# A change to a kernel

A Trainium2 kernel in raw Bass. Each change is traced through the code before it is run; then its result is given, and at the end why.

## The inputs

The reference program's inputs, by name, type and shape:

~~~text
x: float32 [8, 128, 128]
ctx_768: float32 [8, 77, 96]
L0_xattn_q_w: float32 [128, 128]
L0_xattn_q_b: float32 [128]
L0_xattn_kv_w: float32 [96, 256]
L0_xattn_kv_b: float32 [256]
L0_xattn_proj_w: float32 [128, 128]
L0_xattn_proj_b: float32 [128]
L0_ffn_norm_scale: float32 [128]
L0_ffn_wg: float32 [128, 16]
L0_ffn_bg: float32 [16]
L0_ffn_w1: float32 [16, 128, 256]
L0_ffn_b1: float32 [16, 256]
L0_ffn_w2: float32 [16, 128, 128]
L0_ffn_b2: float32 [16, 128]
L1_xattn_Wq: float32 [128, 1024]
L1_xattn_Wk: float32 [96, 1024]
L1_xattn_Wv: float32 [96, 1024]
L1_xattn_Wo: float32 [1024, 128]
L1_xattn_bo: float32 [128]
L1_ffn_Wr: float32 [128, 8]
L1_ffn_br: float32 [8]
L1_ffn_W1: float32 [8, 128, 512]
L1_ffn_b1: float32 [8, 512]
L1_ffn_W2: float32 [8, 512, 128]
L1_ffn_b2: float32 [8, 128]
~~~

## The kernel

This version passes the check below. Parts that the changes do not touch are left out, as marked.

~~~python
from contextlib import ExitStack
import numpy as np
import concourse.bass as bass
from concourse import mybir
ALU = mybir.AluOpType
ACT = mybir.ActivationFunctionType
F32 = mybir.dt.float32
I32 = mybir.dt.int32
U32 = mybir.dt.uint32
AX_X = mybir.AxisListType.X
B = 8
T = 128
D = 128
M = 77
DC = 96
NH = 16
HD = (8, 64)
NG = 4
GH = NH // NG
GM = GH * M
E = (16, 8)
TOPK = (4, 1)
CAND = 8
REGION = CAND + 1
TILES = (48, 16)
FF = (128, 512)
WCOL = (2 * 128 + 128 + 2, 512 + 512 + 4)
EPS = 1e-5
# ... lines 29 to 36 stand in the diff
C_ONE = C_LT + 128
C_IOTA = C_ONE + 128
C_HEAD = C_IOTA + 48
C_RB = C_HEAD + 4
C_PL = C_RB + 16
C_PL_W = 3 + 16
C_NH = C_PL + 2 * C_PL_W
C_ALL = C_NH + 1
def shape_constants():
    c = np.zeros((128, C_ALL), np.float32)
    p = np.arange(128)
    c[:, C_ID:C_ID + 128] = np.eye(128)
    c[:, C_LT:C_LT + 128] = p[:, None] < p[None, :]
    c[:, C_ONE:C_ONE + 128] = 1
    c[:, C_IOTA:C_IOTA + 48] = np.arange(48)
    c[:, C_HEAD:C_HEAD + 4] = (p[:, None] % 32) // 8 == np.arange(4)[None, :]
    c[:, C_RB:C_RB + 16] = np.arange(16) * REGION * 128
    for layer in range(2):
# ... lines 55 to 62 left out
def plan_banks():
    job, count = {}, {}
    def use(bank, *what):
        count[bank] = count.get(bank, 0) + 1
        job[(bank, *what)] = count[bank]
# ... lines 68 to 71 left out
    for n in range(2):
        use(f"S{n}", "xT0", n)
    for n in range(2):
        use(f"S{2 + n}", "q0", n)
    def scores(layer, b):
        for g in range(NG):
            use(f"S{g}", "scores", layer, b, g)
    def attention(layer):
        for b in range(B + 3):
# ... lines 81 to 90 left out
            if b < B:
                use("T0", "pT", layer, b, 0)
            if 0 <= b - 2 < B:
                use("M", "xnT", layer, b - 2)
            if b < B:
                use("T1", "pT", layer, b, 1)
            if 0 <= b - 1 < B:
                use("O" if layer else "M", "proj", layer, b - 1)
            if b < B:
                use("O", "pv", layer, b, 0)
                use("T0", "pT", layer, b, 2)
            if 0 <= b - 2 < B:
                use("M", "logits", layer, b - 2)
            if b < B:
                if layer:
                    use("O", "pv", layer, b, 1)
                use("T1", "pT", layer, b, 3)
            if 0 <= b - 3 < B:
                use("M", "rank", layer, b - 3)
            if b + 1 < B:
                scores(layer, b + 1)
            if layer and b < B:
                use("M", "pv", layer, b, 2)
                use("O", "pv", layer, b, 3)
    def tables(layer):
        use("O", "count", layer)
        use("O", "pos", layer)
        use("O", "table", layer)
        use("M", "start", layer)
        for n in range(2):
            use(f"T{n}", "gT", layer, n)
# ... lines 122 to 130 stand in the diff
        use(f"S{n % 4}", "k1", n)
        if n == 7:
            tables(0)
    loop(0)
    for n in range(16):
        use(f"S{n % 4}", "v1", n)
    use("M", "xT", 0)
    use("M", "q", 0, 0)
    use("M", "q", 0, 1)
    scores(1, 0)
    attention(1)
# ... lines 142 to 148 stand in the diff
    rows = (REGION * E[0] + 1) * 128
    xs_dram = nc.dram_tensor("dispatched", [rows, D], F32, kind="Internal").ap()
    ys_dram = [nc.dram_tensor(f"expert_out{n}", [TILES[n] * 128, D], F32, kind="Internal").ap() for n in range(2)]
    with ExitStack() as ctx:
        def sb(name, shape, dt=F32):
            return ctx.enter_context(nc.sbuf_tensor(name, shape, dt))
        def sem(name):
            return ctx.enter_context(nc.semaphore(name))
        bank = {n: ctx.enter_context(nc.psum_tensor(f"bank_{n}", [128, 512], F32))
                for n in ("S0", "S1", "S2", "S3", "T0", "T1", "O", "M")}
        filled = {n: sem(f"filled_{n}") for n in bank}
        freed = {n: sem(f"freed_{n}") for n in bank}
        C = sb("C", [128, C_ALL])
        ident = C[:, C_ID:C_ID + 128]
        before = C[:, C_LT:C_LT + 128]
        ones = C[:, C_ONE:C_ONE + 128]
# ... lines 165 to 176 left out
        pw_sb = sb("pw_sb", [128, 128])
        pb_sb = sb("pb_sb", [128, 128])
        ns_sb = sb("ns_sb", [128, 128])
        wg_sb = sb("wg_sb", [128, 16])
        bg_sb = sb("bg_sb", [128, 16])
        b20_sb = sb("b20_sb", [16, 128])
        Wq_sb = sb("Wq_sb", [128, 1024])
        Wk_sb = sb("Wk_sb", [DC, 1024])
        Wv_sb = sb("Wv_sb", [DC, 1024])
        Wo_sb = sb("Wo_sb", [128, 8, 128])
        bo_sb = sb("bo_sb", [128, 128])
        Wr_sb = sb("Wr_sb", [128, 8])
        br_sb = sb("br_sb", [128, 8])
        b21_sb = sb("b21_sb", [8, 128])
        wr_l, br_l, b2_l = (wg_sb, Wr_sb), (bg_sb, br_sb), (b20_sb, b21_sb)
        QT0 = sb("QT0", [128, B * T])
# ... lines 193 to 199 stand in the diff
        scratch = sb("scratch", [128, 2 * NG * GM])
        P = scratch[:].rearrange("p (s g c) -> p s g c", s=2, g=NG)
        PT = sb("PT", [M, NG, GH * 128])
        negmax = sb("negmax", [128, NG, GH])
        recip = sb("recip", [128, NG, NH])
        OS = sb("OS", [128, NH * 64])
        OT = sb("OT", [128, 8, 128])
        XNT = sb("XNT", [128, 128])
        zeros = sb("zeros", [128, 128])
        st6 = sb("st6", [128, B, 6])
        mv = sb("mv", [128, B, 2])
        var_eps = sb("var_eps", [128, B])
        rstd = sb("rstd", [128, B])
        rms = sb("rms", [128, B])
        rrms = sb("rrms", [128, B])
        lg = sb("lg", [128, 16])
# ... lines 216 to 223 left out
        mask = sb("mask", [128, B, 16])
        mcum = sb("mcum", [128, B, 16])
        posm = sb("posm", [128, 16])
        prod = sb("prod", [128, 4, 16])
        slot_f = sb("slot_f", [128, B, 4])
        slot_u = sb("slot_u", [128, B, 4], U32)
        gfp = sb("gfp", [128, B, 4, 16])
        gf = sb("gf", [128, B, 16])
        mexp = sb("mexp", [128, 16, CAND])
        act_c = sb("act_c", [128, 1])
        act_bc = sb("act_bc", [128, 128])
        pos_c = sb("pos_c", [128, 1])
        ohj = sb("ohj", [128, 48])
        table = sb("table", [1, 96], I32)
        region_shift = sb("region_shift", [128, 16])
        red = sb("red", [128, B, 4])
# ... lines 240 to 248 stand in the diff
        hs = sb("hs", [128, 8, 128])
        h1 = (ha, hb)
        yo = sb("yo", [128, 8, 128])
        ld_x = [sem(f"ld_x{n}") for n in range(2)]
        ld_a = sem("ld_a")
        ld_b = sem("ld_b")
        ld_c = sem("ld_c")
        dve_step = sem("dve_step")
        pool_step = sem("pool_step")
        ones_v = sem("ones_v")
        zero_set = sem("zero_set")
        zeroed = [sem(f"zeroed{n}") for n in range(REGION)]
        xb_ready = sem("xb_ready")
        ln_stats = sem("ln_stats")
        ln_rstd = sem("ln_rstd")
        xa_ready = sem("xa_ready")
        exp_done = sem("exp_done")
        rt_stats = sem("rt_stats")
        rt_rstd = sem("rt_rstd")
        xn_ready = sem("xn_ready")
        vdif_ready = sem("vdif_ready")
        vexp_ready = sem("vexp_ready")
        mask_ready = sem("mask_ready")
        slot_ready = sem("slot_ready")
        scattered = [sem(f"scattered{n}") for n in range(2)]
        gf_ready = sem("gf_ready")
        mexp_ready = sem("mexp_ready")
        act_ready = sem("act_ready")
        ohj_ready = sem("ohj_ready")
        yslot_ready = sem("yslot_ready")
# ... lines 279 to 287 stand in the diff
        y_out = [[sem(f"y_out{n}_{half}") for half in range(2)] for n in range(2)]
        hu_ready = sem("hu_ready")
        out_done = sem("out_done")
        def J(b, *what):
            return job[(b, *what)]
        def obank(layer, what):
            return "O" if layer else "M"
        def pvbank(layer, g):
            return "M" if layer and g == 2 else "O"
        def pvjob(layer, b, g):
            bk = pvbank(layer, g)
            return bk, J(bk, "pv", layer, b, g if layer else 0)
        S_OFF = (0, B * NG)
# ... lines 301 to 338 stand in the diff
            for u in range(unit):
                engine.dma_start(wbuf[:, unit * q + u, :],
                                 wp[bass.ds(experts[u], 1), :, :].rearrange("e p n -> p (e n)"))\
                    .then_inc(w_in[layer][q], 16)
        block = ctx.enter_context(nc.Block())
        @block.sync
        def _(sp):
            xv = x.rearrange("b t d -> t b d")
            sp.dma_start(X[:, 0:4, :], xv[:, 0:4, :]).then_inc(ld_x[0], 16)
            sp.dma_start(X[:, 4:8, :], xv[:, 4:8, :]).then_inc(ld_x[1], 16)
            sp.dma_start(qw_sb[:], q_w).then_inc(ld_a, 16)
            sp.dma_start(qb_sb[:], q_b).then_inc(ld_a, 16)
            sp.dma_start(pb_sb[:], proj_b.partition_broadcast(128)).then_inc(ld_b, 16)
            sp.dma_start(pw_sb[:], proj_w).then_inc(ld_b, 16)
            sp.dma_start(ns_sb[:], norm_s.partition_broadcast(128)).then_inc(ld_b, 16)
            sp.dma_start(wg_sb[:], wg).then_inc(ld_b, 16)
            sp.dma_start(bg_sb[:], bg.partition_broadcast(128)).then_inc(ld_b, 16)
            sp.dma_start(b20_sb[:], b2_0).then_inc(ld_b, 16)
            sp.wait_ge(zero_set, 1)
            xz = xs_dram[0:REGION * E[0] * 128, :].rearrange("(e r p) d -> r p e d", r=REGION, p=128)
            for r in range(REGION):
                sp.dma_start(xz[r], zeros[:, None, :].to_broadcast([128, E[0], D])).then_inc(zeroed[r], 16)
            sp.dma_start(xs_dram[REGION * E[0] * 128:rows, :], zeros[:, :]).then_inc(zeroed[REGION - 1], 16)
            sp.dma_start(Wk_sb[:], Wk).then_inc(ld_c, 16)
            sp.dma_start(Wv_sb[:], Wv).then_inc(ld_c, 16)
            sp.dma_start(Wq_sb[:], Wq).then_inc(ld_c, 16)
            sp.dma_start(Wo_sb[:], Wo).then_inc(ld_c, 16)
            sp.dma_start(bo_sb[:], bo.partition_broadcast(128)).then_inc(ld_c, 16)
            sp.dma_start(Wr_sb[:], Wr).then_inc(ld_c, 16)
            sp.dma_start(br_sb[:], br.partition_broadcast(128)).then_inc(ld_c, 16)
            sp.dma_start(b21_sb[:], b2_1).then_inc(ld_c, 16)
            for layer in range(2):
                sp.wait_ge(freed["O"], J("O", "table", layer))
                def step(i, p, first, last):
                    if layer == 0 and not last:
# ... lines 374 to 381 stand in the diff
            for n in range(2):
                for half in range(2):
                    sp.wait_ge(y_out[n][half], 16 * TURNS[n])
            sp.wait_ge(out_done, 16 * B)
        @block.gpsimd
        def _(pool):
            steps = [0]
            def link(ins):
                steps[0] += 1
                ins.then_inc(pool_step, 1)
# ... lines 392 to 398 stand in the diff
            pool.wait_ge(ld_a, LD_A)
            pool.wait_ge(ln_stats, 1)
            for b in range(B):
                ins = rsqrt_eps(rstd[:, b:b + 1], var_eps[:, b:b + 1], mv[:, b, 1:2], 1)
                ins.then_inc(ln_rstd, 1)
            pool.wait_ge(ld_b, LD_B)
            for b in range(B):
                nc.gpsimd.tensor_tensor(XB[:, b, :], X[:, b, :], pb_sb[:], ALU.add).then_inc(xb_ready, 1)
            def route_rstd(layer, b):
                pool.wait_ge(rt_stats, layer * B + b + 1)
                if layer == 0:
                    link(rsqrt_eps(rstd[:, b:b + 1], var_eps[:, b:b + 1], mv[:, b, 1:2], 1))
                    link(nc.gpsimd.tensor_scalar(rms[:, b:b + 1], mv[:, b, 1:2], rstd[:, b:b + 1], rstd[:, b:b + 1],
                                                 ALU.mult, ALU.mult))
                    rsqrt_eps(rrms[:, b:b + 1], var_eps[:, b:b + 1], rms[:, b:b + 1], 1).then_inc(rt_rstd, 1)
                else:
                    rsqrt_eps(rstd[:, b:b + 1], var_eps[:, b:b + 1], mv[:, b, 1:2], 1).then_inc(rt_rstd, 1)
            def scatter(layer, b):
# ... lines 417 to 419 left out
                for k in range(TOPK[layer]):
                    nc.gpsimd.indirect_dma_start(
                        out=xs_dram, out_offset=bass.IndirectOffsetOnAxis(ap=slot_u[:, b, k:k + 1], axis=0),
                        in_=XN[:, b, :], in_offset=None).then_inc(scattered[layer], 16)
            def gather(layer, b):
                if b >= 2:
                    pool.wait_ge(combined, layer * B + b - 1)
                for k in range(TOPK[layer]):
                    nc.gpsimd.indirect_dma_start(
                        out=G[:, b % 2, k, :], out_offset=None, in_=ys_dram[layer],
                        in_offset=bass.IndirectOffsetOnAxis(ap=yslot[:, b, k:k + 1], axis=0))\
                        .then_inc(gathered[b % 2], 16)
            def ln_pow(b):
                pool.wait_ge(ln_stats, b + 2)
                rsqrt_eps(rstd[:, b:b + 1], var_eps[:, b:b + 1], mv[:, b, 1:2], 1).then_inc(ln_rstd, 1)
            for b in range(B + 3):
                if 0 <= b - 1 < B:
                    route_rstd(0, b - 1)
                if 0 <= b - 3 < B:
# ... lines 439 to 452 stand in the diff
            pool.wait_ge(zeroed[REGION - 1], 32)
            expert_loop(pool, expert_steps(0), 0, 2)
# ... lines 455 to 460 stand in the diff
            gather(0, 2)
            ln_pow(1)
            for b in range(B + 3):
                if b + 3 < B:
                    gather(0, b + 3)
                if b + 2 < B:
                    ln_pow(b + 2)
                if 0 <= b - 1 < B:
                    route_rstd(1, b - 1)
                if 0 <= b - 3 < B:
                    scatter(1, b - 3)
            pool.wait_ge(freed["O"], J("O", "table", 1))
            pool.wait_ge(scattered[1], 16 * B * TOPK[1])
            expert_loop(pool, expert_steps(1), 1, 0)
            pool.wait_ge(yslot_ready, 2)
            for half in range(2):
                pool.wait_ge(y_out[1][half], 16 * TURNS[1])
            pool.wait_ge(combined, B)
            for b in range(B):
                gather(1, b)
        @block.scalar
        def _(act):
            act.dma_start(C[:], cst).then_inc(ld_a, 16)
            act.dma_start(ctx_sb[:], ctxT).then_inc(ld_a, 16)
            act.dma_start(kvw_sb[:], kv_w).then_inc(ld_a, 16)
            act.dma_start(kvb_sb[:], kv_b).then_inc(ld_a, 16)
            def copy_out(bk, n, dst, src, func=ACT.Copy, **kw):
# ... lines 488 to 494 stand in the diff
                         bank[bk][0:M, :].rearrange("p (b h d) -> p b h d", b=4, h=NH))
            copy_out("S0", J("S0", "xT0", 0), XT0[:, 0:512], bank["S0"][:])
            copy_out("S2", J("S2", "q0", 0), QT0[:, 0:512], bank["S2"][:], ACT.Identity, bias=qb_sb[:, 0:1])
            def exps(layer, b, g):
                act.wait_ge(freed[f"S{g}"], J(f"S{g}", "scores", layer, b, g))
                pg = P[:, b % 2, g, :]
                nc.scalar.activation(pg, pg, ACT.Exp, scale=float(HD[layer]) ** -0.5).then_inc(exp_done, 1)
            def pT_out(layer, b, g):
                if b > 0:
                    bk, n = pvjob(layer, b - 1, g)
                    act.wait_ge(filled[bk], n)
                elif layer:
                    bk, n = pvjob(0, B - 1, g)
                    act.wait_ge(filled[bk], n)
                bk = f"T{g % 2}"
# ... lines 510 to 514 left out
            def q_out(b, n):
                if b >= 2:
                    act.wait_ge(filled["S3"], J("S3", "scores", 1, b - 2, 3))
# ... lines 518 to 560 left out
                        exps(layer, b + 1, 2)
                        exps(layer, b + 1, 3)
            def gT_out(layer):
                for n in range(2):
                    bk = f"T{n}"
                    copy_out(bk, J(bk, "gT", layer, n), gfT[0:E[layer], 512 * n:512 * n + 512],
                             bank[bk][0:E[layer], :])
            attention(0)
            for n in range(16):
                bk = f"S{n % 4}"
                c, half = n // 2, n % 2
                copy_out(bk, J(bk, "k1", n), K1[:, c, 308 * half:308 * half + 308], bank[bk][:, 0:308])
                if n == 7:
                    gT_out(0)
            def expert_steps(layer):
                unit = UNIT[layer]
# ... lines 577 to 613 stand in the diff
            expert_loop(act, expert_steps(0), 0, LAG_Y[0])
            for n in range(16):
                bk = f"S{n % 4}"
                b, half = n // 2, n % 2
                copy_out(bk, J(bk, "v1", n), V1[:, b, 8 * half:8 * half + 8, 0:64],
                         bank[bk][0:M, :].rearrange("p (h d) -> p h d", h=8))
            xT_out(0)
            q_out(0, 0)
            q_out(0, 1)
            attention(1)
            gT_out(1)
            expert_loop(act, expert_steps(1), 1, LAG_Y[1])
            for b in range(B):
                act.wait_ge(combined, B + b + 1)
                act.dma_start(out[b], X[:, b, :]).then_inc(out_done, 16)
        @block.vector
        def _(dve):
            steps = [0]
# ... lines 632 to 654 left out
            dve.wait_ge(filled["S1"], J("S1", "xT0", 1))
            nc.vector.tensor_copy(XT0[:, 512:1024], bank["S1"][:]).then_inc(freed["S1"], 1)
            dve.wait_ge(filled["S3"], J("S3", "q0", 1))
            nc.vector.tensor_scalar(QT0[:, 512:1024], bank["S3"][:], qb_sb[:, 0:1], None, ALU.add)\
                .then_inc(freed["S3"], 1)
            def shift(layer, b, g):
                bk = f"S{g}"
# ... lines 662 to 664 left out
                tb = f"T{g % 2}"
                if b >= 2:
                    dve.wait_ge(filled[tb], J(tb, "pT", layer, b - 2, g))
                elif layer:
                    dve.wait_ge(filled[tb], J(tb, "pT", 0, B - 2 + b, g))
# ... lines 670 to 672 left out
            def pv_out(layer, b, g):
                bk, n = pvjob(layer, b, g)
                d = HD[layer]
                heads = GH if layer else NH
# ... lines 677 to 714 left out
                nc.vector.tensor_tensor(lg[:, 0:e], bank["M"][:, 0:e], br_l[layer][:, 0:e], ALU.add)\
# ... lines 716 to 739 left out
                nc.vector.tensor_tensor(posm[:, 0:e], bank["M"][:, 0:e], C[:, C_RB:C_RB + e], ALU.add)\
# ... lines 741 to 746 left out
            def combine(layer, b):
# ... lines 748 to 750 left out
                per = 16 * k
                total = per * (b // 2 + 1) + (16 * TOPK[0] * (B // 2) if layer else 0)
# ... lines 753 to 798 left out
            def tables(layer):
# ... lines 800 to 802 left out
                nt = TILES[layer]
# ... lines 804 to 812 left out
                dve.wait_ge(filled["O"], J("O", "count", layer))
                nc.vector.tensor_tensor(act_c[0:nc_, :], bank["O"][0:nc_, 0:1], C[0:nc_, o:o + 1], ALU.is_gt)\
                    .then_inc(freed["O"], 1)
                dve.wait_ge(freed["O"], J("O", "count", layer))
# ... lines 817 to 819 left out
                nc.vector.tensor_copy(pos_c[0:nc_, :], bank["O"][0:nc_, 0:1]).then_inc(freed["O"], 1)
# ... lines 821 to 823 left out
                dve.wait_ge(filled["O"], J("O", "table", layer))
                nc.vector.tensor_scalar(table[0:1, 0:nt], bank["O"][0:1, 0:nt], float(REGION * e), None, ALU.add)
                ins = nc.vector.tensor_copy(table[0:1, nt:2 * nt], bank["O"][0:1, nt:2 * nt])
                ins.then_inc(freed["O"], 1)
                dve.wait_ge(freed["O"], J("O", "table", layer))
                dve.wait_ge(filled["M"], J("M", "start", layer))
                nc.vector.tensor_tensor(region_shift[:, 0:e], bank["M"][:, 0:e], C[:, C_RB:C_RB + e], ALU.subtract)\
# ... lines 831 to 845 left out
                for b in range(B):
                    ins = nc.vector.tensor_reduce(gf[:, b, 0:e], gfp[:, b, 0:k, 0:e].rearrange("p k e -> p e k"),
                                                  AX_X, ALU.add)
                ins.then_inc(gf_ready, 1)
            def base(layer):
                if layer == 0:
                    link(nc.vector.tensor_tensor(XR[:], XR[:], XF[:], ALU.add))
                for n in range(2):
                    bk = f"T{n}"
                    dve.wait_ge(filled[bk], J(bk, "b2", layer, n))
                    xr = XR[:, 4 * n:4 * n + 4, :]
                    nc.vector.tensor_tensor(xr, bank[bk][:].rearrange("p (b d) -> p b d", b=4), xr, ALU.add)\
                        .then_inc(freed[bk], 1)
                dve.wait_ge(freed["T1"], J("T1", "b2", layer, 1))
            attention(0)
            tables(0)
# ... lines 862 to 877 stand in the diff
                                                        w0[:, wt, 384:385], LIMIT, ALU.add, ALU.min)
                                ins = nc.vector.tensor_scalar(hb[:, v, :], bank[hbk][:, 256 * u + 128:256 * u + 256],
                                                              w0[:, wt, 385:386], LIMIT + 1.0, ALU.add, ALU.min)
                        else:
                            for c in range(4):
# ... lines 883 to 898 stand in the diff
            dve.wait_ge(ld_c, LD_C)
            combine(0, 0)
            combine(0, 1)
            attn_norm(0)
            attn_norm(1)
            attention(1)
            tables(1)
            base(1)
            expert_loop(dve, expert_steps(1), 1, LAG_H)
            for b in range(B):
                combine(1, b)
        @block.tensor
        def _(pe):
            def use(bk, n):
                if n > 1:
                    pe.wait_ge(freed[bk], n - 1)
# ... lines 915 to 929 left out
            for n in range(2):
                bk = f"S{n}"
                o = use(bk, J(bk, "xT0", n))
                for c in range(4):
                    pe.wait_ge(xa_ready, 4 * n + c + 1)
                    ins = nc.tensor.transpose(o[:, 128 * c:128 * c + 128], XA[:, 4 * n + c, :], ident)
                ins.then_inc(filled[bk], 1)
            for n in range(2):
                bk = f"S{2 + n}"
                o = use(bk, J(bk, "q0", n))
                pe.wait_ge(freed[f"S{n}"], J(f"S{n}", "xT0", n))
                nc.tensor.matmul(o[:], qw_sb[:], XT0[:, 512 * n:512 * n + 512], start=True, stop=True)\
                    .then_inc(filled[bk], 1)
            def scores(layer, b):
                if layer == 0 and b == 0:
                    for n in range(2):
                        pe.wait_ge(freed[f"T{n}"], J(f"T{n}", "k0", n))
                        pe.wait_ge(freed[f"S{2 + n}"], J(f"S{2 + n}", "q0", n))
                for g in range(NG):
                    use(f"S{g}", J(f"S{g}", "scores", layer, b, g))
                if layer == 0:
                    for g in range(NG):
                        r = slice(32 * g, 32 * g + 32)
                        nc.tensor.matmul(bank[f"S{g}"][:, 0:GM], QT0[r, T * b:T * b + T],
                                         KX0[r, :, M * b:M * b + M], start=True, stop=True)\
                            .then_inc(filled[f"S{g}"], 1)
                else:
                    pe.wait_ge(freed["M"], J("M", "q", b, 1))
                    if b == 0:
                        for n in range(4):
                            pe.wait_ge(freed[f"S{n}"], J(f"S{n}", "k1", 12 + n))
                    for h in range(NH):
                        r = slice(64 * (h % 2), 64 * (h % 2) + 64)
                        bk = f"S{2 * (h // 8) + h % 2}"
                        j = (h // 2) % 4
                        ins = nc.tensor.matmul(bank[bk][:, M * j:M * j + M], QT1[r, b % 2, h // 2, :],
                                               K1[r, h // 2, M * b:M * b + M], start=True, stop=True)
                        if j == 3:
                            ins.then_inc(filled[bk], 1)
            def probsT(layer, b, g):
                bk = f"T{g % 2}"
                o = use(bk, J(bk, "pT", layer, b, g))
                pe.wait_ge(exp_done, S_OFF[layer] + NG * b + g + 1)
                for j in range(GH):
                    ins = nc.tensor.transpose(o[0:M, 128 * j:128 * j + 128], P[:, b % 2, g, M * j:M * j + M], ident)
                ins.then_inc(filled[bk], 1)
            def pv(layer, b, g):
                bk, n = pvjob(layer, b, g)
                if layer or g == 0:
                    use(bk, n)
                if layer == 0 and b == 0 and g == 0:
# ... lines 981 to 986 stand in the diff
                pe.wait_ge(freed[tb], J(tb, "pT", layer, b, g))
                d = HD[layer] + 1
                for j in range(GH):
                    h = 8 * (g // 2) + 2 * j + g % 2 if layer else GH * g + j
                    c = j if layer else h
                    v = (V0, V1)[layer]
                    ins = nc.tensor.matmul(bank[bk][:, d * c:d * c + d], PT[:, g, 128 * j:128 * j + 128],
                                           v[:, b, h, :], start=True, stop=True)
                if layer or g == NG - 1:
                    ins.then_inc(filled[bk], 1)
            def outT(layer, b, n):
                bk = obank(layer, "oT")
                o = use(bk, J(bk, "oT", layer, b, n))
                if layer:
                    if n == 0:
                        pe.wait_ge(freed["M"], J("M", "pv", 1, b, 2))
                        pe.wait_ge(freed["O"], J("O", "pv", 1, b, 3))
                    for c in range(4):
                        cc = 4 * n + c
                        ins = nc.tensor.transpose(o[:, 128 * c:128 * c + 128], OS[:, 128 * cc:128 * cc + 128], ident)
                else:
                    pe.wait_ge(freed["O"], J("O", "pv", 0, b, 0))
                    ins = nc.tensor.transpose(o[:, 0:128], OS[:, 0:128], ident)
# ... lines 1010 to 1022 left out
            def xnT(layer, b):
                o = use("M", J("M", "xnT", layer, b))
                pe.wait_ge(xn_ready, layer * B + b + 1)
                nc.tensor.transpose(o[:, 0:128], XN[:, b, :], ident).then_inc(filled["M"], 1)
# ... lines 1027 to 1029 left out
                nc.tensor.matmul(o[:, 0:e], XNT[:], wr_l[layer][:], start=True, stop=True).then_inc(filled["M"], 1)
# ... lines 1031 to 1038 left out
            def xT(b):
                o = use("M", J("M", "xT", b))
                pe.wait_ge(xa_ready, B + b + 1)
                nc.tensor.transpose(o[:, 0:128], XA[:, b, :], ident).then_inc(filled["M"], 1)
# ... lines 1043 to 1082 left out
            def tables(layer):
# ... lines 1084 to 1086 left out
                nt = TILES[layer]
                ps = use("O", J("O", "count", layer))
# ... lines 1089 to 1095 left out
                use("O", J("O", "table", layer))
# ... lines 1097 to 1103 left out
                for m in range(2):
                    ps = use(f"T{m}", J(f"T{m}", "gT", layer, m))
                    pe.wait_ge(gf_ready, layer + 1)
                    for c in range(4):
                        ins = nc.tensor.transpose(ps[0:e, 128 * c:128 * c + 128], gf[:, 4 * m + c, 0:e], ident)
# ... lines 1109 to 1114 left out
                                               b2_l[layer][:], start=True, stop=True)
                    ins.then_inc(filled[f"T{m}"], 1)
            scores(0, 0)
            attention(0)
            pe.wait_ge(ld_c, LD_C)
            for n in range(16):
                bk = f"S{n % 4}"
                c, half = n // 2, n % 2
                o = use(bk, J(bk, "k1", n))
                nc.tensor.matmul(o[:, 0:308], Wk_sb[:, 128 * c:128 * c + 128], ctx_sb[:, 308 * half:308 * half + 308],
                                 start=True, stop=True).then_inc(filled[bk], 1)
                if n == 7:
                    tables(0)
            def expert_steps(layer):
                unit = UNIT[layer]
                def step(i, p, first, last):
# ... lines 1131 to 1143 stand in the diff
                        pe.wait_ge(freed[tb], unit_use(tb, layer, i, d, q))
                        pe.wait_ge(freed[hbk], unit_use(hbk, layer, i, d, q) - 1)
                        pe.wait_ge(w_in[layer][q], 16 * unit * i + 16 * unit * (d + 1))
                        wbuf = (w0, w1)[layer]
                        for c in range(4):
                            u, half = (c // 2, c % 2) if layer == 0 else (0, c)
                            ins = nc.tensor.matmul(bank[hbk][:, 128 * c:128 * c + 128],
# ... lines 1151 to 1165 stand in the diff
                            for c in range(4):
                                ins = nc.tensor.matmul(bank[yb][:, 0:128], h1[q % 2][:, c, :],
                                                       w1[:, q, 512 + 128 * c:640 + 128 * c],
                                                       start=(c == 0), stop=(c == 3))
                        ins.then_inc(filled[yb], 1)
                return step
            expert_loop(pe, expert_steps(0), 0, LAG_Y[0])
            for n in range(16):
                bk = f"S{n % 4}"
                b, half = n // 2, n % 2
                o = use(bk, J(bk, "v1", n))
                nc.tensor.matmul(o[0:M, :], ctx_sb[:, M * b:M * b + M], Wv_sb[:, 512 * half:512 * half + 512],
                                 start=True, stop=True).then_inc(filled[bk], 1)
            xT(0)
            q(0, 0)
            q(0, 1)
# ... lines 1182 to 1184 left out
            expert_loop(pe, expert_steps(1), 1, LAG_Y[1])
# ... lines 1186 to 1188 left out
def kernel(x, ctx_768, L0_xattn_q_w, L0_xattn_q_b, L0_xattn_kv_w, L0_xattn_kv_b, L0_xattn_proj_w, L0_xattn_proj_b,
# ... lines 1190 to 1196 left out
    w1, b1 = a(L0_ffn_w1), a(L0_ffn_b1)
    pack0 = np.concatenate([w1[:, :, 0::2], w1[:, :, 1::2], a(L0_ffn_w2), b1[:, 0::2, None], b1[:, 1::2, None]], axis=2)
# ... lines 1199 to 1225 left out
    arrays = {k: np.ascontiguousarray(v) for k, v in arrays.items()}
    nc = bacc.Bacc("TRN2", target_bir_lowering=False, num_devices=1)
    aps = {k: nc.dram_tensor(f"{k}_dram", v.shape, mybir.dt.from_np(v.dtype), kind="ExternalInput").ap()
           for k, v in arrays.items()}
    out = nc.dram_tensor("out_dram", (B, T, D), F32, kind="ExternalOutput").ap()
    build(nc, out=out, **aps)
    r = run_bass_kernel_spmd(nc, [{f"{k}_dram": v for k, v in arrays.items()}], core_ids=[0])
    return r.results[0]["out_dram"]
~~~

## The check

Each version is built for the chip and then run in the instruction-level simulator with its race detector on. The run must end, and the outputs must be finite and agree with the reference within bounds. A version can fail by a data race, a semaphore race, a deadlock, NaN or inf, wrong values, a read of memory that it has not written, or a refusal by the build. The simulator fills memory that was never written with NaN and refuses most reads of bytes that still belong to an earlier tile.

## Change 1, to the kernel above

~~~diff
--- before.py
+++ after.py
@@ -29,8 +29,9 @@
 LIMIT = 7.0
 ALPHA = 1.702
 UNIT = (2, 1)
-DEPTH = 4
-TURNS = tuple(TILES[n] // (UNIT[n] * DEPTH) for n in range(2))
+DEPTH = (8, 4)
+RING = 4
+TURNS = tuple(TILES[n] // (UNIT[n] * DEPTH[n]) for n in range(2))
 LAG_H, LAG_HS, LAG_Y = 1, 2, (3, 2)
 C_ID = 0
 C_LT = C_ID + 128
@@ -122,9 +123,9 @@
         for n in range(2):
             use(f"T{n}", "b2", layer, n)
     def loop(layer):
-        for bank, per in LOOP_USES.items():
+        for bank, share in LOOP_SHARE.items():
             job[(bank, "loop", layer)] = count[bank]
-            count[bank] += per * TURNS[layer]
+            count[bank] += DEPTH[layer] // share * TURNS[layer]
     scores(0, 0)
     attention(0)
     for n in range(16):
@@ -142,7 +143,7 @@
     tables(1)
     loop(1)
     return job
-LOOP_USES = {"T0": 2, "T1": 2, "S0": 1, "S1": 1, "S2": 1, "S3": 1, "O": 2, "M": 2}
+LOOP_SHARE = {"T0": 2, "T1": 2, "S0": 4, "S1": 4, "S2": 4, "S3": 4, "O": 2, "M": 2}
 def build(nc, x, ctxT, cst, q_w, q_b, kv_w, kv_b, proj_w, proj_b, norm_s, wg, bg, wp0, b2_0,
           Wq, Wk, Wv, Wo, bo, Wr, br, wp1, b2_1, out):
     job = plan_banks()
@@ -193,7 +194,10 @@
         KX0 = sb("KX0", [128, GH, B * M])
         V0 = sb("V0", [M, B, NH, HD[0] + 1])
         K1 = sb("K1", [128, 8, B * M])
-        V1 = sb("V1", [M, B, NH, HD[1] + 1])
+        shared = sb("shared", [128, max([B * NH * (HD[1] + 1)] + [DEPTH[n] * UNIT[n] * WCOL[n] for n in range(2)])])
+        V1 = shared[0:M, 0:B * NH * (HD[1] + 1)].rearrange("p (b h d) -> p b h d", b=B, h=NH)
+        w0 = shared[:, 0:DEPTH[0] * UNIT[0] * WCOL[0]].rearrange("p (u c) -> p u c", c=WCOL[0])
+        w1 = shared[:, 0:DEPTH[1] * UNIT[1] * WCOL[1]].rearrange("p (u c) -> p u c", c=WCOL[1])
         XT1 = sb("XT1", [128, 128])
         QT1 = sb("QT1", [128, 2, 8, 128])
         XT0 = QT1[:, 0, :, :].rearrange("p c t -> p (c t)")
@@ -240,9 +244,6 @@
         yslot = sb("yslot", [128, B, 4], U32)
         gfT = sb("gfT", [16, B * 128])
         G = sb("G", [128, 2, 4, 128])
-        wring = sb("wring", [128, DEPTH * max(UNIT[n] * WCOL[n] for n in range(2))])
-        w0 = wring[:, 0:DEPTH * UNIT[0] * WCOL[0]].rearrange("p (u c) -> p u c", c=WCOL[0])
-        w1 = wring[:, 0:DEPTH * UNIT[1] * WCOL[1]].rearrange("p (u c) -> p u c", c=WCOL[1])
         xin = sb("xin", [128, 8, 128])
         xeT = sb("xeT", [128, 4, 128])
         ha, hb, th, hu = (scratch[:, 512 * n:512 * n + 512].rearrange("p (u t) -> p u t", u=4) for n in range(4))
@@ -279,9 +280,9 @@
         base_ready = sem("base_ready")
         gathered = [sem(f"gathered{n}") for n in range(2)]
         combined = sem("combined")
-        x_in = [[sem(f"x_in{n}_{q}") for q in range(DEPTH)] for n in range(2)]
-        w_in = [[sem(f"w_in{n}_{q}") for q in range(DEPTH)] for n in range(2)]
-        x_odd_in = [sem(f"x_odd_in{q}") for q in range(DEPTH)]
+        x_in = [[sem(f"x_in{n}_{q}") for q in range(RING)] for n in range(2)]
+        w_in = [[sem(f"w_in{n}_{q}") for q in range(DEPTH[n])] for n in range(2)]
+        x_odd_in = [sem(f"x_odd_in{q}") for q in range(RING)]
         bias_up = sem("bias_up")
         th_ready = sem("th_ready")
         hs_ready = sem("hs_ready")
@@ -301,38 +302,41 @@
         def tbank(q):
             return f"T{q % 2}"
         def hbank(q):
-            return f"S{q}"
+            return f"S{q % 4}"
         def ybank(q):
             return ("O", "M")[q % 2]
         def unit_use(bk, layer, i, d, q):
-            per = LOOP_USES[bk]
-            return i * per + (J(bk, "loop", layer) + per * d + (q // 2 if per == 2 else 0) + 1)
+            per = DEPTH[layer] // LOOP_SHARE[bk]
+            return i * per + (J(bk, "loop", layer) + per * d + q // LOOP_SHARE[bk] + 1)
+        def unit_count(layer, i, d, q, ring=1):
+            return i * (DEPTH[layer] // ring) + (DEPTH[layer] * d + q) // ring + 1
         def expert_loop(engine, step, layer, deepest):
-            for p in range(DEPTH):
+            for p in range(DEPTH[layer]):
                 step(0, p, True, False)
             with engine.Fori(1, TURNS[layer]) as i:
-                for p in range(DEPTH):
+                for p in range(DEPTH[layer]):
                     step(i, p, False, False)
             for p in range(deepest):
                 step(TURNS[layer], p, False, True)
-        def at(p, lag, first, last):
-            d, q = (p - lag) // DEPTH, (p - lag) % DEPTH
+        def at(layer, p, lag, first, last):
+            d, q = (p - lag) // DEPTH[layer], (p - lag) % DEPTH[layer]
             if first and d < 0 or last and d >= 0:
                 return None
             return d, q
         def load_tokens(engine, layer, i, p, u, first, signal):
             unit = UNIT[layer]
-            row = engine.value_load(table[0:1, bass.ds((i * DEPTH + p) * unit + u, 1)],
+            row = engine.value_load(table[0:1, bass.ds(i * (DEPTH[layer] * unit) + (p * unit + u), 1)],
                                     min_val=0, max_val=REGION * E[layer])
             row = engine.snap(row * 128)
-            if not first:
-                engine.wait_ge(filled[tbank(p)], unit_use(tbank(p), layer, i, -1, p))
-            engine.dma_start(xin[:, unit * p + u, :], xs_dram[bass.ds(row, 128), :]).then_inc(signal, 16)
+            before_it = at(layer, p, RING, first, False)
+            if before_it:
+                engine.wait_ge(filled[tbank(p)], unit_use(tbank(p), layer, i, *before_it))
+            engine.dma_start(xin[:, unit * (p % RING) + u, :], xs_dram[bass.ds(row, 128), :]).then_inc(signal, 16)
         def load_weights(engine, layer, i, d, q, first):
             unit = UNIT[layer]
             wp, wbuf = ((wp0, w0), (wp1, w1))[layer]
             experts = [engine.value_load(
-                table[0:1, bass.ds(i * (DEPTH * unit) + ((DEPTH * d + q) * unit + u + TILES[layer]), 1)],
+                table[0:1, bass.ds(i * (DEPTH[layer] * unit) + ((DEPTH[layer] * d + q) * unit + u + TILES[layer]), 1)],
                 min_val=0, max_val=E[layer] - 1) for u in range(unit)]
             if not first:
                 engine.wait_ge(filled[ybank(q)], unit_use(ybank(q), layer, i, d - 1, q))
@@ -374,8 +378,8 @@
                         if first and p == 0:
                             sp.wait_ge(scattered[0], 16 * B * TOPK[0])
                             sp.wait_ge(zeroed[REGION - 1], 32)
-                        load_tokens(sp, 0, i, p, 1, first, x_odd_in[p])
-                    where = at(p, 1, first, last)
+                        load_tokens(sp, 0, i, p, 1, first, x_odd_in[p % RING])
+                    where = at(layer, p, 1, first, last)
                     if where:
                         load_weights(sp, layer, i, *where, first)
                 expert_loop(sp, step, layer, 1)
@@ -392,7 +396,6 @@
                 pool.wait_ge(pool_step, steps[0])
             nc.gpsimd.memset(zeros[:], 0.0).then_inc(zero_set, 1)
             nc.gpsimd.memset(V0[:], 1.0).then_inc(ones_v, 1)
-            nc.gpsimd.memset(V1[:], 1.0).then_inc(ones_v, 1)
             def rsqrt_eps(dst, tmp, src, n):
                 link(nc.gpsimd.tensor_scalar(tmp, src, EPS, None, ALU.add))
                 return nc.gpsimd.tensor_tensor(dst, tmp, C[:, C_NH:C_NH + 1].to_broadcast([128, n]) if n > 1 else C[:, C_NH:C_NH + 1], ALU.pow)
@@ -439,14 +442,14 @@
                     scatter(0, b - 3)
             def expert_steps(layer):
                 def step(i, p, first, last):
-                    where = at(p, 2, first, last)
+                    where = at(layer, p, 2, first, last)
                     if layer == 0 and where:
                         d, q = where
                         pool.wait_ge(w_in[0][q], 32 * i + 32 * (d + 1))
                         nc.gpsimd.tensor_tensor(w0[:, 2 * q:2 * q + 2, 385], w0[:, 2 * q:2 * q + 2, 385],
                                                 ones[:, 0:2], ALU.add).then_inc(bias_up, 1)
                     if not last:
-                        load_tokens(pool, layer, i, p, 0, first, x_in[layer][p])
+                        load_tokens(pool, layer, i, p, 0, first, x_in[layer][p % RING])
                 return step
             pool.wait_ge(freed["O"], J("O", "table", 0))
             pool.wait_ge(scattered[0], 16 * B * TOPK[0])
@@ -455,6 +458,7 @@
             pool.wait_ge(yslot_ready, 1)
             for half in range(2):
                 pool.wait_ge(y_out[0][half], 16 * TURNS[0])
+            nc.gpsimd.memset(V1[:, :, :, HD[1]:HD[1] + 1], 1.0).then_inc(ones_v, 1)
             gather(0, 0)
             gather(0, 1)
             ln_pow(0)
@@ -488,7 +492,7 @@
                 act.wait_ge(filled[bk], n)
                 nc.scalar.activation(dst, src, func, **kw).then_inc(freed[bk], 1)
             act.wait_ge(ld_a, LD_A)
-            act.wait_ge(ones_v, 2)
+            act.wait_ge(ones_v, 1)
             for n in range(2):
                 bk = ("O", "M")[n]
                 copy_out(bk, J(bk, "v0", n), V0[:, 4 * n:4 * n + 4, :, 0:8],
@@ -577,37 +581,39 @@
                 w = 128 * unit
                 def step(i, p, first, last):
                     if not last:
-                        if not first or p >= 2:
-                            d, q = (p - 2) // DEPTH, (p - 2) % DEPTH
-                            act.wait_ge(filled[hbank(q)], unit_use(hbank(q), layer, i, d, q))
+                        two_before = at(layer, p, 2, first, False)
+                        if two_before:
+                            hbk = hbank(two_before[1])
+                            act.wait_ge(filled[hbk], unit_use(hbk, layer, i, *two_before))
                         tb = tbank(p)
                         act.wait_ge(filled[tb], unit_use(tb, layer, i, 0, p))
                         x0 = unit * (p % 2)
                         nc.scalar.activation(xeT[:, x0:x0 + unit, :],
                                              bank[tb][:, 0:w].rearrange("p (u t) -> p u t", u=unit), ACT.Copy)\
                             .then_inc(freed[tb], 1)
-                    where = at(p, LAG_H, first, last)
+                    where = at(layer, p, LAG_H, first, last)
                     if layer == 0 and where:
                         d, q = where
                         s2 = slice(2 * (q % 2), 2 * (q % 2) + 2)
                         act.wait_ge(freed[hbank(q)], unit_use(hbank(q), 0, i, d, q))
                         nc.scalar.activation(th[:, s2, :], ha[:, s2, :], ACT.Tanh, scale=ALPHA / 2)\
                             .then_inc(th_ready, 1)
-                    where = at(p, LAG_Y[layer], first, last)
+                    where = at(layer, p, LAG_Y[layer], first, last)
                     if where:
                         d, q = where
-                        yb, half = ybank(q), q // 2
-                        if q % 2 == 0 and not first:
-                            act.wait_ge(y_out[layer][half], 16 * i + 16 * d)
+                        yb, r = ybank(q), q % RING
+                        half = r // 2
+                        if q % 2 == 0 and at(layer, p, LAG_Y[layer] + RING, first, last and q >= DEPTH[layer]):
+                            act.wait_ge(y_out[layer][half], 16 * unit_count(layer, i, d, q, RING) - 16)
                         act.wait_ge(filled[yb], unit_use(yb, layer, i, d, q))
-                        nc.scalar.activation(yo[:, unit * q:unit * q + unit, :],
+                        nc.scalar.activation(yo[:, unit * r:unit * r + unit, :],
                                              bank[yb][:, 0:w].rearrange("p (u t) -> p u t", u=unit),
                                              ACT.Copy, scale=(0.5, 1.0)[layer]).then_inc(freed[yb], 1)
                         if q % 2 == 1:
-                            for r in (q - 1, q):
-                                act.wait_ge(freed[ybank(r)], unit_use(ybank(r), layer, i, d, r))
+                            for written in (q - 1, q):
+                                act.wait_ge(freed[ybank(written)], unit_use(ybank(written), layer, i, d, written))
                             act.dma_start(
-                                ys_dram[layer][bass.ds(i * (4 * w) + (4 * d + 2 * half) * w, 2 * w), :]
+                                ys_dram[layer][bass.ds(i * (DEPTH[layer] * w) + (DEPTH[layer] * d + q - 1) * w, 2 * w), :]
                                 .rearrange("(u p) d -> p u d", p=128),
                                 yo[:, 2 * half * unit:2 * (half + 1) * unit, :]).then_inc(y_out[layer][half], 16)
                 return step
@@ -862,16 +868,16 @@
             base(0)
             def expert_steps(layer):
                 def step(i, p, first, last):
-                    where = at(p, LAG_H, first, last)
+                    where = at(layer, p, LAG_H, first, last)
                     if where:
                         d, q = where
                         hbk = hbank(q)
                         n = unit_use(hbk, layer, i, d, q)
                         dve.wait_ge(filled[hbk], n)
                         if layer == 0:
-                            dve.wait_ge(bias_up, DEPTH * i + DEPTH * d + q + 1)
+                            dve.wait_ge(bias_up, unit_count(0, i, d, q))
                             if not first or p > LAG_HS:
-                                dve.wait_ge(hs_ready, DEPTH * i + DEPTH * d + q - 1)
+                                dve.wait_ge(hs_ready, unit_count(0, i, d, q) - 2)
                             for u in range(2):
                                 v, wt = 2 * (q % 2) + u, 2 * q + u
                                 nc.vector.tensor_scalar(ha[:, v, :], bank[hbk][:, 256 * u:256 * u + 128],
@@ -883,16 +889,17 @@
                                 ins = nc.vector.tensor_scalar(h1[q % 2][:, c, :], bank[hbk][:, 128 * c:128 * c + 128],
                                                               w1[:, q, 1024 + c:1025 + c], 0.0, ALU.add, ALU.max)
                         ins.then_inc(freed[hbk], 1)
-                    where = at(p, LAG_HS, first, last)
+                    where = at(layer, p, LAG_HS, first, last)
                     if layer == 0 and where:
                         d, q = where
                         s2 = slice(2 * (q % 2), 2 * (q % 2) + 2)
-                        number = DEPTH * i + DEPTH * d + q + 1
+                        number = unit_count(0, i, d, q)
+                        r = q % RING
                         dve.wait_ge(th_ready, number)
                         nc.vector.scalar_tensor_tensor(hu[:, s2, :], th[:, s2, :], 1.0, ha[:, s2, :],
                                                        ALU.add, ALU.mult).then_inc(hu_ready, 1)
                         dve.wait_ge(hu_ready, number)
-                        nc.vector.scalar_tensor_tensor(hs[:, 2 * q:2 * q + 2, :], hb[:, s2, :], 1.0 - LIMIT,
+                        nc.vector.scalar_tensor_tensor(hs[:, 2 * r:2 * r + 2, :], hb[:, s2, :], 1.0 - LIMIT,
                                                        hu[:, s2, :], ALU.max, ALU.mult).then_inc(hs_ready, 1)
                 return step
             expert_loop(dve, expert_steps(0), 0, LAG_HS)
@@ -981,6 +988,7 @@
                     for m in range(2):
                         pe.wait_ge(freed[("O", "M")[m]], J(("O", "M")[m], "v0", m))
                 if layer == 1 and b == 0 and g == 0:
+                    pe.wait_ge(ones_v, 2)
                     for m in range(4):
                         pe.wait_ge(freed[f"S{m}"], J(f"S{m}", "v1", 12 + m))
                 tb = f"T{g % 2}"
@@ -1131,13 +1139,14 @@
                     if not last:
                         tb = tbank(p)
                         pe.wait_ge(freed[tb], unit_use(tb, layer, i, 0, p) - 1)
-                        pe.wait_ge(x_in[layer][p], 16 * i + 16)
+                        r = p % RING
+                        pe.wait_ge(x_in[layer][r], 16 * unit_count(layer, i, 0, p, RING))
                         if layer == 0:
-                            pe.wait_ge(x_odd_in[p], 16 * i + 16)
+                            pe.wait_ge(x_odd_in[r], 16 * unit_count(layer, i, 0, p, RING))
                         for u in range(unit):
-                            ins = nc.tensor.transpose(bank[tb][:, 128 * u:128 * u + 128], xin[:, unit * p + u, :], ident)
+                            ins = nc.tensor.transpose(bank[tb][:, 128 * u:128 * u + 128], xin[:, unit * r + u, :], ident)
                         ins.then_inc(filled[tb], 1)
-                    where = at(p, LAG_H, first, last)
+                    where = at(layer, p, LAG_H, first, last)
                     if where:
                         d, q = where
                         tb, hbk = tbank(q), hbank(q)
@@ -1151,15 +1160,15 @@
                                                    wbuf[:, unit * q + u, 128 * half:128 * half + 128],
                                                    xeT[:, unit * (q % 2) + u, :], start=True, stop=True)
                         ins.then_inc(filled[hbk], 1)
-                    where = at(p, LAG_Y[layer], first, last)
+                    where = at(layer, p, LAG_Y[layer], first, last)
                     if where:
                         d, q = where
                         yb = ybank(q)
                         pe.wait_ge(freed[yb], unit_use(yb, layer, i, d, q) - 1)
                         if layer == 0:
-                            pe.wait_ge(hs_ready, DEPTH * i + DEPTH * d + q + 1)
+                            pe.wait_ge(hs_ready, unit_count(0, i, d, q))
                             for u in range(2):
-                                ins = nc.tensor.matmul(bank[yb][:, 128 * u:128 * u + 128], hs[:, 2 * q + u, :],
+                                ins = nc.tensor.matmul(bank[yb][:, 128 * u:128 * u + 128], hs[:, 2 * (q % RING) + u, :],
                                                        w0[:, 2 * q + u, 256:384], start=True, stop=True)
                         else:
                             pe.wait_ge(freed[hbank(q)], unit_use(hbank(q), 1, i, d, q))
~~~

### Trace

1. Diff in order.
- Constants: `DEPTH = (8, 4)`, `RING = 4`, and `TURNS` becomes 48/(2·8) = 3 and 16/(1·4) = 4. The old values were 6 and 4.
- `loop` and `LOOP_SHARE`: PSUM job counts per bank.
- `shared`: V1, w0 and w1 become views of one SBUF tensor, and `wring` goes.
- Semaphores: `w_in` gets 8 + 4 entries; `x_in` and `x_odd_in` stay at four per list.
- `hbank`, `unit_use`, `unit_count`, `at`, `load_tokens`, `load_weights`: indices.
- SP and Pool steps: ring indices. The full V1 memset at the start is removed, and a ones-column memset comes after Pool's loop 0.
- ScalarE: `ones_v` wait 2 to 1, xeT wait, yo ring, y_out wait, output rows.
- VectorE: counts, hs ring. TensorE: `ones_v` wait of 2 before the first layer 1 pv, x_in counts, hs ring.

2. Bank counts. Layer 0 gives T, O and M 8//2 = 4 jobs a turn, times 3 = 12 (before 2·6 = 12). S banks get 2·3 = 6, as before. `unit_use` for S1, q=5, turn 0: J + 5//4 + 1 = J+2, the second job on S1. For T0, i=1, d=-1, q=4: 4 + J - 4 + 2 + 1 = J+3, the third job. Layer 1 reduces to the old numbers. The counts agree.

3. Does the xin ring of four get overwritten early? At first, p=4, `before_it` is (0, 0) and the load waits filled T0 ≥ J+1, the transpose of unit 0. At i=1, p=0 it is (-1, 4), J+3, unit 4. TensorE waits 16·(2i + p//4 + 1) on `x_in[0][r]`: 16 for p=0, 32 for p=4, 48 for i=1, p=0. The load of unit p+4 follows the transpose of unit p, so two DMAs never share a semaphore in flight. This ring holds.

4. Weights. SP loads unit (d, q) after filled ybank for (d-1, q). At i=1, p=0 the unit is (-1, 7), with wait 4 + J - 8 + 3 + 1 = J, which is before the loop; the slot is fresh, so that is right. In the last call, i=3, p=0, unit 7 of turn 2 waits for unit 7 of turn 1. `w_in[0][q]` rises by 32 a turn, matching `32 * i + 32 * (d + 1)`. In order.

5. hs ring. VectorE writes hs for unit n in step n+2 after waiting filled H(n+1). TensorE issued H(n+1) in step n+2, after Y(n-2) in step n+1, and the skill's TensorE page states that matmuls complete in program order. Y(n-4) has therefore read its slot before it is rewritten.

6. yo and y_out. Each turn of layer 0 has four output DMAs: q=1 (r=1, half 0), q=3 (half 1), q=5 (r=1, half 0), q=7 (half 1). Each half gets two a turn. The wait before yo slot 0 at q=4, turn 0 is 16·2 - 16 = 16, one DMA landed. At q=0, i=1: 16·3 - 16 = 32, two landed. In the last call, p=1, q=6, d=-1: 16·6 - 16 = 80, five landed. ScalarE's own waits are right, and at most one DMA per half is in flight. Final value per half: 6·16 = 96.

7. Who else waits on y_out? Pool, unchanged: `pool.wait_ge(y_out[0][half], 16 * TURNS[0])`. `TURNS[0]` is now 3, so the threshold is 48, where it used to be 96 with six turns of one DMA each. The value 48 arrives after the third DMA per half: units 0-1, 4-5, 8-9 for half 0 and 2-3, 6-7, 10-11 for half 1. Units 12 to 23 need not be done. SP's closing wait has the same shortfall.

8. Does anything else hold Pool until the end of the loop? Its last own step is the bias add of unit 23, after `w_in[0][7]` ≥ 96, which says only that the weights landed. `yslot_ready` ≥ 1 is raised in a left-out VectorE line; even one raised after VectorE's loop would cover H reads and hs writes, not the last Y matmuls of TensorE or the last output DMAs. No printed wait covers them.

9. What does Pool do next? `nc.gpsimd.memset(V1[:, :, :, HD[1]:HD[1] + 1], 1.0)` writes partitions 0-76 of `shared` at columns 65k + 64. w0 spans columns 0 to 6175. Slot 14 (q=7, u=0) spans 5404 to 5789. k=87 gives 5719, offset 315 in that slot, inside the w2 range 256:384. TensorE's Y matmul of unit 23 reads `w0[:, 2 * q + u, 256:384]` there. k=83 gives 5459, offset 55, in the half that the H matmul of unit 23 reads. Pool's write comes after its bias add of unit 23, while Y(23) still needs H, tanh and hs. The memset is unordered with these reads, and on likely timing comes before them.

10. The following `gather(0, 0)` reads `ys_dram[0]` rows at data-dependent slots. Rows of units 12 to 23 may not be written, so DRAM has an unordered read and write as well, possibly of unwritten bytes. It is issued after the memset.

11. Remaining places. ScalarE's V1 copies follow its loop and filled of every Y job, so w0 is finished there. V1 data uses columns 0:64 of each head and the memset column 64, so they are disjoint. `ones_v` reaches 2 only after the late memset, and pv of layer 1 waits for it. Pool does not depend on pv there, so no cycle forms. Layer 1 loads into w1 wait freed O at table 1, after the pv matmuls in TensorE order. Layer 1 y_out is 4·16 = 64 = 16·TURNS[1]. `shared` is 8320 floats where V1 plus wring took 12432, so space shrinks.

12. Weighing: the loop's own arithmetic holds. The stale threshold 48 against a final 96 leaves the V1 memset unordered with the w0 reads of late units on every schedule, and the ys_dram gathers unordered with late output DMAs. The race detector should report the SBUF conflict on `shared` first, or the DRAM one; wrong values or NaN would only follow. The forecast is a data race.

Verdict before the run: it fails with a data race (chance of passing: 3 in 100).

### Result

The version failed with a data race.

~~~text
RaceCondition: Single-core race (core 0)
WRITE(shared) without proper synchronization with prior op READ(shared) which is PE instruction #537, but this WRITE is only synchronized with PE instructions through #536.
Prior Instruction I-5565 :  PE Matmult wait:S[w_in0_2]>=R[PE_tmp_5522] out=[dt.float32@bank_S2_set:[[512, 128], [1, 128]]] in=[dt.float32@xeT_set:[[512, 128], [1, 128]], dt.float32@shared_set+1544:[[8320, 128], [1, 128]]] start_tensor_calc=True stop_tensor_calc=True tile_size=(128, 128) tile_position=(0, 0) 
Current Instruction I-1760 :  PL Memset wait:S[y_out0_1]>=48 out=[dt.float32@shared_set+64:[[8320, 77], [65, 128]]] mode=Const constant=1065353216  update:S[ones_v]++1
~~~

## Trying a fix

Step 7 found it. Pool's Memset, the current write, waits `y_out0_1` >= 48 of 96; offset 1544 in the prior PE read is slot 4, q=2, unit 18 of turn 2. Thresholds need the factor `DEPTH[n] // RING`, also in SP's closing wait and, by form, Pool's layer 1 wait.

~~~diff
--- before.py
+++ after.py
@@ -386,5 +386,5 @@
             for n in range(2):
                 for half in range(2):
-                    sp.wait_ge(y_out[n][half], 16 * TURNS[n])
+                    sp.wait_ge(y_out[n][half], 16 * (DEPTH[n] // RING) * TURNS[n])
             sp.wait_ge(out_done, 16 * B)
         @block.gpsimd
@@ -458,5 +458,5 @@
             pool.wait_ge(yslot_ready, 1)
             for half in range(2):
-                pool.wait_ge(y_out[0][half], 16 * TURNS[0])
+                pool.wait_ge(y_out[0][half], 16 * (DEPTH[0] // RING) * TURNS[0])
             nc.gpsimd.memset(V1[:, :, :, HD[1]:HD[1] + 1], 1.0).then_inc(ones_v, 1)
             gather(0, 0)
@@ -479,5 +479,5 @@
             pool.wait_ge(yslot_ready, 2)
             for half in range(2):
-                pool.wait_ge(y_out[1][half], 16 * TURNS[1])
+                pool.wait_ge(y_out[1][half], 16 * (DEPTH[1] // RING) * TURNS[1])
             pool.wait_ge(combined, B)
             for b in range(B):
~~~

At 96 on both halves the output DMAs of units 20 to 23 have landed, after ScalarE's copies and TensorE's last Y matmuls, so every w0 read and ys_dram write precedes the memset and gathers. ScalarE issues six DMAs per half without needing Pool's later work, so 96 is reachable. Layer 1 stays at 64. No space changes. The remaining risk is a second conflict on `shared` in left-out lines. Chance of passing: 90 in 100.

The patched version passed the check.

The run confirms that thresholds of 96 close the reported race and that no second fault showed; the patched version was not run on a chip. The patch cures the fault and gives up nothing of the change: Pool again waits for all of layer 0's output DMAs, as it did before. The three hunks ran together, so none is proven alone; the factor is 4 // 4 = 1 for layer 1, whose waits keep 64.

## Why change 1 failed

A wait that stands for "the loop is finished" has to ask for the increments that the loop makes, here 16 times turns times stores per turn on each semaphore. The rule comes from the code; the runs bear it out.

Before the change each half was stored once a turn, so `TURNS` was also the number of stores. V1 also had its own tensor and its memset ran at the start, away from the weights.

A chip would be exposed too: the architecture page of the Trainium skill calls unsynchronised concurrent access a real hazard, and here 1.0 could replace weights not yet read (not run).

The trace in hindsight. The forecast was right, and by the real cause. Step 7 decided it: "The value 48 arrives after the third DMA per half", against six.

Step 8 is false in "which says only that the weights landed". SP issues the unit 23 load after `filled[ybank(q)]` for unit 15, so Pool is ordered after Y(15). Step 7's "Units 12 to 23 need not be done" holds for the value 48 alone; with this wait Y(12) to Y(15) are done, though their stores need not have landed. Pool's token load for unit 23 adds the transpose of unit 19. The earliest exposed read is thus H(18), not the unit 23 reads of step 9, which are exposed as well.

Step 9's "on likely timing comes before them" is a guess. Step 8 met a left-out line for `yslot_ready`; the result shows it gave no cover.

Step 10's second fault, gathers of `ys_dram[0]` against late stores, was not reported; the patched version closes it with the same 96.

To carry over. When a loop's turn count or the number of increments per turn changes, recompute the final value of each semaphore and compare it with every wait outside the loop, above all where the change newly aliases a buffer behind such a wait.
